# A change to a kernel

A Trainium2 kernel in raw Bass. Each change is traced through the code before it is run; then its result is given, and at the end why.

## The inputs

From the reference program:

~~~python
kernel_name = 'mk_gnn_resnorm_d4_gnn_r16_31a1ea'
~~~

The reference program's inputs, by name, type and shape:

~~~text
x: float32 [3125, 64]
src: int32 [103125]
dst: int32 [103125]
edge_attr_16: float32 [103125, 16]
edge_type_16: int32 [103125]
edge_type_4: int32 [103125]
edge_weight1: float32 [103125, 1]
L0_gnn_We: float32 [16, 64]
L0_gnn_be: float32 [64]
L0_gnn_W1: float32 [64, 64]
L0_gnn_b1: float32 [64]
L0_gnn_W2: float32 [64, 64]
L0_gnn_b2: float32 [64]
L1_gnn_We1: float32 [64, 128]
L1_gnn_as_e1: float32 [8, 16]
L1_gnn_ad_e1: float32 [8, 16]
L1_gnn_b_e1: float32 [128]
L1_gnn_bn1_g: float32 [128]
L1_gnn_bn1_b: float32 [128]
L1_gnn_We2: float32 [128, 256]
L1_gnn_as_e2: float32 [8, 32]
L1_gnn_ad_e2: float32 [8, 32]
L1_gnn_b_e2: float32 [32]
L1_gnn_Wd1: float32 [32, 128]
L1_gnn_as_d1: float32 [8, 16]
L1_gnn_ad_d1: float32 [8, 16]
L1_gnn_b_d1: float32 [128]
L1_gnn_bn2_g: float32 [128]
L1_gnn_bn2_b: float32 [128]
L1_gnn_Wd2: float32 [128, 512]
L1_gnn_as_d2: float32 [8, 64]
L1_gnn_ad_d2: float32 [8, 64]
L1_gnn_b_d2: float32 [64]
L2_gnn_W: float32 [4, 64, 64]
L2_gnn_b: float32 [4, 64]
L2_gnn_w_ih: float32 [192, 64]
L2_gnn_w_hh: float32 [192, 64]
L2_gnn_b_ih: float32 [192]
L2_gnn_b_hh: float32 [192]
L3_gnn_weight: float32 [16, 64, 64]
~~~

## The kernel

This version passes the check below. Parts that the changes do not touch are left out, as marked.

~~~python
from contextlib import ExitStack
import concourse.bass as bass
from concourse import mybir
ALU = mybir.AluOpType
ACT = mybir.ActivationFunctionType
AX = mybir.AxisListType.X
F32 = mybir.dt.float32
I32 = mybir.dt.int32
N, E, D = 3125, 103125, 64
NB = 25
NP = NB * 128
ACW = NP + 128
NT = 806
NTP = 812
SP, SL = 116, 896
K = 13
NG = NT // K
BIG = 1.0e30
CH = [(c, min(512, N - c)) for c in range(0, N, 512)]
CHP = [(c, min(512, NP - c)) for c in range(0, NP, 512)]
class Engine:
    def __init__(self, eng, sem):
        self.e, self.sem, self.n, self.seen = eng, sem, 0, {}
    def wait(self, *tokens):
        for t in tokens:
            if t is None:
                continue
            s, v = t
            if self.seen.get(s.name, 0) < v:
                self.seen[s.name] = v
                self.e.wait_ge(s, v)
    def did(self, ins):
        self.n += 1
        ins.then_inc(self.sem, 1)
        return (self.sem, self.n)
    @property
    def last(self):
        return (self.sem, self.n) if self.n else None
def build(nc, I, out):
    with ExitStack() as ctx:
        ctx.enter_context(nc.allow_non_contiguous_dma(reason="bias columns"))
        def sb(name, shape, dt=F32):
            return ctx.enter_context(nc.sbuf_tensor(name, shape, dt))
        def sem(name):
            return ctx.enter_context(nc.semaphore(name))
        V = Engine(nc.vector, sem("s_dve"))
        A = Engine(nc.scalar, sem("s_act"))
        T = Engine(nc.tensor, sem("s_pe"))
        G = Engine(nc.gpsimd, sem("s_pool"))
        S = Engine(nc.sync, sem("s_sync"))
        ps = [ctx.enter_context(nc.psum_tensor(f"ps{i}", [128, 512], F32)) for i in range(8)]
        bank = [None] * 8
        nsem = [0]
        class Dma:
            def __init__(self, name):
                nsem[0] += 1
                self.sem, self.n = sem(f"d_{name}"), 0
            def start(self, q, dst, src, after=()):
                q.wait(*after)
                q.e.dma_start(dst, src).then_inc(self.sem, 16)
                self.n += 16
                return self.all
            @property
            def all(self):
                return (self.sem, self.n)
        def dram(name, shape, dt=F32):
            return nc.dram_tensor(name, shape, dt).ap()
        ident = sb("ident", [128, 128])
        iota = sb("iota", [128, 128])
        ones = sb("ones", [1, 128])
# ... lines 71 to 82 left out
        ACC = sb("ACC", [128, 8 * SL + 8 * NTP])
        acc4 = ACC[:, 0:4 * ACW].rearrange("p (i n) -> p i n", i=4)
        acc = acc4[:, 0, :]
        accD = sb("accD", [8, ACW])
        wsT = sb("wsT", [128, NTP])
        sdn = sb("sdn", [128, NB, 8])
        idx4 = acc4[:, 1, 0:NT].bitcast(I32)
        idx16 = acc4[:, 1, NT:2 * NT].bitcast(I32)
        ew = acc4[:, 1, 2 * NT:3 * NT]
        R = 8 * K
        trow = sb("trow_s", [8, 3, NT])
        cst = sb("cst_s", [128, 1216])
        hmask, kmask = cst[0:R, 0:8], cst[0:R, 8:8 + K]
        hmT = cst[0:8, 32:32 + R]
        hx = {16: cst[0:8, 160:288], 32: cst[0:8, 288:544], 64: cst[0:8, 544:1056]}
        sel = {32: cst[:, 1056:1088], 64: cst[:, 1088:1152]}
        small = sb("small", [128, 256])
# ... lines 100 to 105 left out
        dl.start(S, xT[0:D, :], I["xT"][:, :])
        G.did(nc.gpsimd.memset(ident[:, :], 0.0))
        G.did(nc.gpsimd.iota(iota[:, :], [[1, 128]], base=0, channel_multiplier=0,
                             allow_small_or_imprecise_dtypes=True))
        G.wait(G.last)
        G.did(nc.gpsimd.affine_select(out=ident[:, :], in_=ident[:, :], compare_op=ALU.not_equal, fill=1.0,
                                      base=0, pattern=[[-1, 128]], channel_multiplier=1))
        t_const = G.last
# ... lines 114 to 118 left out
        V.did(nc.vector.tensor_tensor(out=ns[:, :], in0=dstS[:, 1:SL + 1], in1=dstS[:, 0:SL], op=ALU.is_equal))
        V.did(nc.vector.tensor_tensor(out=ne[:, :], in0=dstS[:, 1:SL + 1], in1=dstS[:, 2:SL + 2], op=ALU.is_equal))
# ... lines 121 to 124 left out
        for i, (a, b) in enumerate(((0, 403), (403, NT))):
            T.did(nc.tensor.matmul(ps[i][:, 0:b - a], ones[0:1, 0:128], brow[:, a:b], start=True, stop=True))
        V.wait(T.last)
        for i, (a, b) in enumerate(((0, 403), (403, NT))):
# ... lines 129 to 131 left out
        bank[0] = bank[1] = V.last
# ... lines 133 to 137 left out
        V.did(nc.vector.tensor_reduce(out=cfl[:, 0:1], in_=ns[:, :], axis=AX, op=ALU.min))
        V.did(nc.vector.tensor_reduce(out=cfl[:, 1:2], in_=ne[:, :], axis=AX, op=ALU.min))
# ... lines 140 to 145 left out
        for k in range(2):
            T.did(nc.tensor.transpose(ps[2][0:8, SP * k:SP * (k + 1)], cb[:, 8 * k:8 * k + 8], ident[0:SP, 0:SP]))
        V.wait(T.last)
        V.did(nc.vector.tensor_copy(frow[:, 0:2, :].rearrange("h a p -> h (a p)"), ps[2][0:8, 0:2 * SP]))
        bank[2] = V.last
        def rv(x):
            return x[:, ::-1]
        def scan(dst, src, back, init):
            V.wait(V.last)
            if back:
                V.did(nc.vector.tensor_tensor_scan(out=rv(dst), data0=rv(ne[:, :]), data1=rv(src), initial=init,
                                                   op0=ALU.mult, op1=ALU.add))
            else:
                V.did(nc.vector.tensor_tensor_scan(out=dst, data0=ns[:, :], data1=src, initial=init,
                                                   op0=ALU.mult, op1=ALU.add))
        def carry(ends, back):
# ... lines 162 to 165 left out
            T.wait(V.last, bank[5], bank[6])
            T.did(nc.tensor.transpose(ps[5][0:1, 0:SP], cmp_, ident[0:SP, 0:SP]))
            V.wait(T.last)
            V.did(nc.vector.tensor_copy(er, ps[5][0:1, 0:SP]))
            V.did(nc.vector.memset(cr[:, SP - 1:SP] if back else cr[:, 0:1], 0.0))
            V.wait(V.last)
            if back:
                V.did(nc.vector.tensor_tensor_scan(out=rv(cr[:, 0:SP - 1]), data0=rv(frow[0:1, 1, 1:SP]),
                                                   data1=rv(er[:, 1:SP]), initial=0.0, op0=ALU.mult, op1=ALU.add))
            else:
                V.did(nc.vector.tensor_tensor_scan(out=cr[:, 1:SP], data0=frow[0:1, 0, 0:SP - 1],
                                                   data1=er[:, 0:SP - 1], initial=0.0, op0=ALU.mult, op1=ALU.add))
            T.wait(V.last)
            T.did(nc.tensor.transpose(ps[6][0:SP, 0:1], cr, ident[0:1, 0:1]))
            V.wait(T.last)
            V.did(nc.vector.tensor_copy(res, ps[6][0:SP, 0:1]))
            bank[5] = bank[6] = V.last
            return res
        def reduce_back(src, a, b):
            scan(a, src, False, 0.0)
            scan(a, src, False, carry(a[:, SL - 1:SL], False))
            V.wait(V.last)
            V.did(nc.vector.tensor_tensor(out=b, in0=a, in1=ne[:, :], op=ALU.mult))
            V.wait(V.last)
            V.did(nc.vector.tensor_tensor(out=a, in0=a, in1=b, op=ALU.subtract))
            scan(b, a, True, 0.0)
            scan(b, a, True, carry(b[:, 0:1], True))
        ws = arena[0:SP, 8000:8000 + SL]
        srcS = arena[0:SP, 4000:4000 + SL].bitcast(I32)
# ... lines 195 to 199 left out
        V.did(nc.vector.tensor_tensor(out=sf, in0=srcS, in1=dstS[:, 1:SL + 1], op=ALU.is_equal))
        V.wait(V.last)
        reduce_back(sf, sa_, sb_)
        V.wait(V.last)
        V.did(nc.vector.tensor_scalar(sb_, sb_, 1.0, None, ALU.max))
        V.wait(V.last)
        V.did(nc.vector.reciprocal(sb_, sb_))
        V.wait(V.last)
        V.did(nc.vector.tensor_tensor(out=ws, in0=sb_, in1=sf, op=ALU.mult))
        V.wait(V.last)
        V.did(nc.vector.tensor_scalar(ws, ws, 1.0, None, ALU.add))
        wv = wsT[:, :].rearrange("p (q c) -> p c q", c=7)
        for c0, m in ((0, 4), (4, 3)):
            k = c0 // 4
            T.wait(V.last, bank[k])
            for c in range(c0, c0 + m):
                T.did(nc.tensor.transpose(ps[k][:, SP * (c - c0):SP * (c - c0) + SP], ws[:, 128 * c:128 * c + 128],
                                          ident[0:SP, 0:SP]))
            V.wait(T.last)
            V.did(nc.vector.tensor_copy(wv[:, c0:c0 + m, :], ps[k][:, 0:SP * m].rearrange("p (c q) -> p c q", q=SP)))
            bank[k] = V.last
        drow = Dma("trow")
# ... lines 222 to 225 left out
        V.did(nc.vector.tensor_tensor(out=whole, in0=ti[:, 0, :], in1=ti[:, 1, :], op=ALU.is_equal))
        V.wait(V.last)
        V.did(nc.vector.tensor_tensor(out=cont, in0=ti[:, 0, :], in1=ti[:, 2, :], op=ALU.is_equal))
        for o in (cont, whole):
            V.wait(V.last)
            V.did(nc.vector.tensor_scalar(o, o, -1.0, BIG, ALU.add, ALU.mult))
        def to_T(dst):
            for b0 in range(0, NB, 4):
                nb = min(4, NB - b0)
                k = (b0 // 4) % 4
                T.wait(V.last, t_const, bank[k])
                for b in range(b0, b0 + nb):
                    T.did(nc.tensor.transpose(ps[k][0:D, 128 * (b - b0):128 * (b - b0) + 128], xn[:, b, :],
                                              ident[:, :]))
                V.wait(T.last, bank[k])
                V.did(nc.vector.tensor_copy(dst[0:D, 128 * b0:128 * (b0 + nb)], ps[k][0:D, 0:128 * nb]))
                bank[k] = V.last
        def layernorm():
            sq = arena[:, 0:NB * D].rearrange("p (b f) -> p b f", f=D)
            mu, var, rs = small[:, 0:NB], small[:, 32:32 + NB], small[:, 64:64 + NB]
            def br(a):
                return a.unsqueeze(2).to_broadcast([128, NB, D])
            V.wait(V.last)
            V.did(nc.vector.tensor_reduce(out=mu, in_=xn[:, :, :], axis=AX, op=ALU.add))
# ... lines 250 to 265 left out
        def add_transposed(src):
            for b0 in range(0, NB, 8):
                nb = min(8, NB - b0)
                k = (b0 // 8) % 4
                T.wait(V.last, t_const, bank[k])
                for b in range(b0, b0 + nb):
                    T.did(nc.tensor.transpose(ps[k][:, D * (b - b0):D * (b - b0) + D], src[0:D, 128 * b:128 * b + 128],
                                              ident[0:D, 0:D]))
                V.wait(T.last)
                V.did(nc.vector.tensor_tensor(out=xn[:, b0:b0 + nb, :], in0=xn[:, b0:b0 + nb, :],
                                              in1=ps[k][:, 0:D * nb].rearrange("p (b f) -> p b f", f=D), op=ALU.add))
                bank[k] = V.last
        def gather_pass(name, table, idx, F, ready, message=None, FA=64, edge=None, pre=None):
# ... lines 279 to 292 left out
            def adds(parts):
                for t0, m, k, done in parts:
                    V.wait(done)
                    for i in range(m):
                        r = nc.vector.value_load(dstT[0:1, t0 + i:t0 + i + 1], min_val=0, max_val=N)
                        a = acc[0:FA, bass.ds(r, 128)]
                        V.wait(V.last)
                        V.did(nc.vector.tensor_tensor(out=a, in0=a, in1=ps[k][0:FA, 128 * i:128 * i + 128],
                                                      op=ALU.add))
                    bank[k] = V.last
            parts = []
            for g in range(NG):
# ... lines 305 to 313 left out
                t_oh = V.did(nc.vector.tensor_tensor(
                    out=oh[b], in0=iota[:, :].unsqueeze(1).to_broadcast([128, K, 128]),
                    in1=rel[:, g * K:(g + 1) * K].unsqueeze(2).to_broadcast([128, K, 128]), op=ALU.is_equal))
                msg, t_msg = message(g, b, gb[b], arrived, o1)
                T.wait(t_oh, t_msg)
                late, parts = parts, []
                for c, (k0, m) in enumerate(chunks):
                    bk = used[0] % 6
                    used[0] += 1
                    if c == 2:
                        adds(late)
                    T.wait(bank[bk])
                    for i in range(m):
                        T.did(nc.tensor.matmul(ps[bk][0:FA, 128 * i:128 * i + 128],
                                               msg[:, k0 + i, :], oh[b][:, k0 + i, :], start=True, stop=True))
                    parts.append((g * K + k0, m, bk, T.last))
                free_g[b] = free_o[b] = T.last
            adds(parts)
        def plain(g, b, gb, arrived, o1):
            return gb, arrived
# ... lines 334 to 336 left out
        dw.start(S, We[0:16, :], I["L0_gnn_We"][:, :])
        dw.start(S, We[16:17, :], I["L0_gnn_be"].unsqueeze(0))
        dw.start(S, W1, I["L0_gnn_W1"][:, :])
        dw.start(S, W2, I["L0_gnn_W2"][:, :])
        dw.start(S, b1, I["L0_gnn_b1"].unsqueeze(1))
        dw.start(S, b2, I["L0_gnn_b2"].unsqueeze(0))
        V.wait(dl.all)
        V.did(nc.vector.tensor_copy(acc[0:D, 0:NP], xT[0:D, :]))
# ... lines 345 to 355 left out
        def gine(g, b, gb, arrived, o1):
# ... lines 357 to 359 left out
            for k in range(K):
                T.did(nc.tensor.matmul(ps[6 + k // 8][:, 64 * (k % 8):64 * (k % 8) + 64],
                                       ea[b][:, 128 * k:128 * k + 128], We, start=True, stop=True))
            st["ea"][b] = T.last
            V.wait(T.last, arrived, st["m"][b])
# ... lines 365 to 380 left out
        V.wait(V.last)
        V.did(nc.vector.tensor_tensor_scan(out=cum, data0=onz, data1=deg, initial=0.0, op0=ALU.mult, op1=ALU.add))
        V.wait(V.last)
        V.did(nc.vector.tensor_tensor(out=cum, in0=cum, in1=deg, op=ALU.subtract))
        T.wait(V.last, bank[7])
        for b in range(NB):
            T.did(nc.tensor.matmul(ps[7][:, b:b + 1], cum[:, 128 * b:128 * b + 128], onz[:, 0:1],
                                   start=True, stop=True))
        V.wait(T.last)
        V.did(nc.vector.tensor_copy(start[:, :], ps[7][:, 0:NB]))
        bank[7] = V.last
        for i, (c, w) in enumerate(CHP):
            k = i % 2
            T.wait(bank[k], V.last)
            T.did(nc.tensor.matmul(ps[k][0:D, 0:w], W1, acc[0:D, c:c + w], start=True, stop=True))
            A.wait(T.last)
            bank[k] = A.did(nc.scalar.activation(xT[0:D, c:c + w], ps[k][0:D, 0:w], ACT.Gelu, bias=b1))
        for b0 in range(0, NB, 8):
# ... lines 399 to 401 left out
            for b in range(b0, b0 + nb):
                o = ps[k][:, D * (b - b0):D * (b - b0) + D]
                T.did(nc.tensor.matmul(o, xT[0:D, 128 * b:128 * b + 128], W2, start=True, stop=False))
                T.did(nc.tensor.matmul(o, ones[0:1, 0:128], b2, start=False, stop=True))
            V.wait(T.last)
            bank[k] = V.did(nc.vector.tensor_tensor(out=xn[:, b0:b0 + nb, :], in0=xn[:, b0:b0 + nb, :],
                                                    in1=ps[k][:, 0:D * nb].rearrange("p (b f) -> p b f", f=D),
                                                    op=ALU.add))
        layernorm()
        to_T(xT)
        def gat(name, kin, C, W_in, as_in, ad_in, dst):
            HC = 8 * C
            RW = HC + 8
            na = HC // 128
            w = wl[0:kin, 0:HC]
            av, dv = wl[:, 512:512 + HC], wl[:, 1024:1024 + HC]
            d = Dma(name + "_w")
            S.wait(T.last, A.last, V.last)
            d.start(S, w, W_in[:, :])
            d.start(S, av, as_in.rearrange("h c -> (h c)").partition_broadcast(128))
            d.start(S, dv, ad_in.rearrange("h c -> (h c)").partition_broadcast(128))
            ht = dram(name + "_h", (NP, RW))
            dtb = dram(name + "_d", (NP, 8))
            hb = [arena[:, j * RW:(j + 1) * RW] for j in range(4)]
            pr = [arena[:, 4 * RW + j * HC:4 * RW + (j + 1) * HC] for j in range(4)]
            dt = [Dma(f"{name}_t{j}") for j in range(4)]
            wr = [None] * 4
            V.wait(d.all, V.last)
            A.wait(V.last)
            for b in range(NB):
                j = b % 4
                T.wait(V.last if b == 0 else None, A.last if b == 0 else None, d.all, bank[j])
                T.did(nc.tensor.matmul(ps[j][:, 0:HC], xT[0:kin, 128 * b:128 * b + 128], w, start=True, stop=True))
                A.wait(T.last, wr[j])
                ta = A.did(nc.scalar.activation(hb[j][:, 8:RW], ps[j][:, 0:HC], ACT.Copy))
                bank[j] = ta
                V.wait(ta, wr[j])
                for k, vec in ((0, av), (1, dv)):
                    V.wait(V.last)
                    V.did(nc.vector.tensor_tensor(out=pr[j], in0=hb[j][:, 8:RW], in1=vec, op=ALU.mult))
                    V.wait(V.last)
                    V.did(nc.vector.tensor_reduce(out=sdn[:, b, :] if k else hb[j][:, 0:8],
                                                  in_=pr[j].rearrange("p (h c) -> p h c", h=8),
                                                  axis=AX, op=ALU.add))
                wr[j] = dt[j].start(S, ht[128 * b:128 * b + 128, :], hb[j], after=(ta, V.last))
            dt[0].start(S, dtb.rearrange("(b p) h -> p b h", p=128), sdn[:, :, :])
            G.wait(*[x.all for x in dt], dz.all, V.last)
            sc = Dma(name + "_sc")
            for b in range(NB):
                rows = min(128, N - 128 * b)
                nc.gpsimd.indirect_dma_start(
                    out=edge_d, out_offset=bass.IndirectOffsetOnAxis(ap=start[0:rows, b:b + 1], axis=0),
                    in_=sdn[0:rows, b, :], in_offset=None).then_inc(sc.sem, 16)
                sc.n += 16
            ini = small[0:SP, 128:136]
            nc.gpsimd.indirect_dma_start(out=ini, out_offset=None, in_=dtb,
                                         in_offset=bass.IndirectOffsetOnAxis(ap=first[:, 0:1], axis=0)
                                         ).then_inc(sc.sem, 16)
            sc.n += 16
            Bf = ACC[0:SP, 0:8 * SL]
            ed = Bf.rearrange("p (j h) -> p j h", h=8)
            t_ed = Dma(name + "_ed")
            t_ed.start(S, Bf, edge_d.rearrange("(p j) h -> p (j h)", p=SP), after=(sc.all,))
            V.wait(t_ed.all, sc.all)
            for h in range(8):
                V.did(nc.vector.tensor_tensor_scan(out=ed[:, :, h], data0=ns[:, :], data1=ed[:, :, h],
                                                   initial=ini[:, h:h + 1], op0=ALU.mult, op1=ALU.add))
            UT = ACC[:, 8 * SL:8 * SL + 8 * NTP]
            stv = UT.rearrange("p (q c h) -> p c h q", c=7, h=8)
            sdt_d = dram(name + "_sdt", (128, 8 * NTP))
            n = 0
            for h in range(8):
                for c0, m in ((0, 4), (4, 3)):
                    k = n % 4
                    T.wait(bank[k], V.last)
                    for c in range(c0, c0 + m):
                        T.did(nc.tensor.transpose(ps[k][:, SP * (c - c0):SP * (c - c0) + SP],
                                                  ed[:, 128 * c:128 * c + 128, h], ident[0:SP, 0:SP]))
                    o, i = stv[:, c0:c0 + m, h, :], ps[k][:, 0:SP * m].rearrange("p (c q) -> p c q", q=SP)
                    if n % 2:
                        A.wait(T.last, t_ed.all)
                        bank[k] = A.did(nc.scalar.activation(o, i, ACT.Copy))
                    else:
                        V.wait(T.last)
                        bank[k] = V.did(nc.vector.tensor_copy(o, i))
                    n += 1
            t_sd = Dma(name + "_sdw")
            t_sd.start(S, sdt_d, UT, after=(A.last, V.last))
            V.wait(t_sd.all, T.last)
            V.did(nc.vector.memset(ACC[:, 0:na * ACW], 0.0))
            V.did(nc.vector.memset(accD[:, :], 0.0))
            V.did(nc.vector.memset(cf[:, :, :], -BIG))
            V.did(nc.vector.memset(nsx[:, :, 128:129], 0.0))
            sg = [sem(f"g{j}_{name}") for j in range(3)]
            sl_ = [sem(f"l{j}_{name}") for j in range(2)]
            gb = [pool[:, j * K * RW:(j + 1) * K * RW].rearrange("p (k f) -> p k f", f=RW) for j in range(3)]
            o0 = 3 * K * RW
            oh = pool[:, o0:o0 + K * 128].rearrange("p (k f) -> p k f", f=128)
            t_oh = [None] * K
            free_g = [None] * 3
            free_l = [None, None]
            rdy = {}
            S.wait(t_sd.all)
            A.wait(V.last)
            def onehot(g, k, used):
                A.wait(used)
                A.did(nc.scalar.activation(oh[:, k, :], iota[:, :], ACT.Abs, scale=-1.0,
                                           bias=rel[:, g * K + k:g * K + k + 1]))
                A.wait(A.last)
                t_oh[k] = A.did(nc.scalar.activation(oh[:, k, :], oh[:, k, :], ACT.Relu, scale=-1.0,
                                                     bias=onec[:, 0:1]))
            def issue(g):
                b, b3 = g % 2, g % 3
                G.wait(free_g[b3])
                for k in range(K):
                    t = g * K + k
                    nc.gpsimd.indirect_dma_start(
                        out=gb[b3][:, k, :], out_offset=None, in_=ht,
                        in_offset=bass.IndirectOffsetOnAxis(ap=srcT[:, t:t + 1], axis=0)).then_inc(sg[b3], 16)
                S.wait(free_l[b])
                S.e.dma_start(dr[:, b, :], I["dstR"][g, :, :]).then_inc(sl_[b], 16)
                S.e.dma_start(sdl[:, b, :], sdt_d[:, R * g:R * g + R]).then_inc(sl_[b], 16)
            def chain(g):
                b, b3 = g % 2, g % 3
                arrived = (sg[b3], 16 * K * (g // 3 + 1))
                loaded = (sl_[b], 32 * (g // 2 + 1))
                V.wait(loaded)
                V.did(nc.vector.tensor_tensor(out=nsx[:, b, 0:128], in0=dr[:, b, 1:129], in1=dr[:, b, 0:128],
                                              op=ALU.is_equal))
                V.did(nc.vector.tensor_tensor(out=eqf[:, b, :], in0=dr[:, b, 1:129],
                                              in1=dr[:, b, 0:1].to_broadcast([R, 128]), op=ALU.is_equal))
                V.wait(V.last)
                V.did(nc.vector.tensor_scalar(pnx[:, b, :], nsx[:, b, 0:128], -1.0, BIG, ALU.add, ALU.mult))
                V.did(nc.vector.tensor_scalar(eqf[:, b, :], eqf[:, b, :], -1.0, BIG, ALU.add, ALU.mult))
                yield
                sv = gb[b3][:, :, 0:8]
                e2 = et[:, b, :]
                e3 = e2.rearrange("p (k h) -> p k h", h=8)
                V.wait(arrived)
                V.did(nc.vector.tensor_tensor(out=e3, in0=sv, in1=sdl[:, b, :].rearrange("p (k h) -> p k h", h=8),
                                              op=ALU.add))
                free_l[b] = V.last
                V.wait(V.last)
                V.did(nc.vector.scalar_tensor_tensor(out=e2, in0=e2, scalar=0.2, in1=e2, op0=ALU.mult, op1=ALU.max))
                T.wait(V.last, bank[6])
                T.did(nc.tensor.transpose(ps[6][0:R, 0:128], e2, ident[:, :]))
                yield
                fw, t1, ml = fwx[:, 0, :], fwx[:, 1, :], fwx[:, 2, :]
                nef = nsx[:, b, 1:129]
                V.wait(T.last, V.last)
                V.did(nc.vector.tensor_tensor_scan(out=fw, data0=pnx[:, b, :], data1=ps[6][0:R, 0:128], initial=-BIG,
                                                   op0=ALU.add, op1=ALU.max))
                bank[6] = V.last
                yield
                V.wait(V.last)
                V.did(nc.vector.tensor_tensor(out=t1, in0=fw, in1=nef, op=ALU.mult))
                V.did(nc.vector.tensor_scalar(lm[:, 0:8], hmask, fw[:, 127:128], None, ALU.mult))
                yield
                V.wait(V.last)
                V.did(nc.vector.tensor_tensor(out=t1, in0=fw, in1=t1, op=ALU.subtract))
                V.wait(V.last)
                V.did(nc.vector.tensor_tensor_scan(out=rv(ml), data0=rv(nef), data1=rv(t1), initial=0.0,
                                                   op0=ALU.mult, op1=ALU.add))
                yield
                V.wait(V.last)
                V.did(nc.vector.tensor_scalar(lm[:, 8:16], hmask, ml[:, 0:1], None, ALU.mult))
                T.wait(V.last, bank[7])
                for j in range(2):
                    T.did(nc.tensor.matmul(ps[7][0:8, 16 * j:16 * j + K], lm[:, 8 * j:8 * j + 8], kmask,
                                           start=True, stop=True))
                yield
                c0, c1 = cf[:, b, :], cf[:, 1 - b, :]
                r0 = rrow[:, :]
                V.wait(T.last, V.last)
                V.did(nc.vector.tensor_copy(c0[:, 0:1], c1[:, K:K + 1]))
                V.did(nc.vector.tensor_tensor_scan(out=c0[:, 1:K + 1], data0=whole[:, g * K:g * K + K],
                                                   data1=ps[7][0:8, 0:K], initial=c1[:, K:K + 1],
                                                   op0=ALU.add, op1=ALU.max))
                V.wait(V.last)
                V.did(nc.vector.tensor_tensor(out=r0, in0=c0[:, 0:K], in1=cont[:, g * K:g * K + K], op=ALU.add))
                V.wait(V.last)
                V.did(nc.vector.tensor_tensor(out=r0, in0=r0, in1=ps[7][0:8, 16:16 + K], op=ALU.max))
                yield
                V.wait(V.last)
                V.did(nc.vector.tensor_tensor(out=r0, in0=c0[:, 0:K], in1=r0, op=ALU.subtract))
                V.wait(V.last)
                V.did(nc.vector.tensor_scalar(r0, r0, 0.0, None, ALU.min))
                gxb = gxs[:, b, :]
                A.wait(V.last)
                A.did(nc.scalar.activation(gxb, r0, ACT.Exp))
                T.wait(V.last)
                T.did(nc.tensor.matmul(ps[7][0:R, 64:64 + K], hmT, c0[:, 0:K], start=True, stop=True))
                T.wait(A.last)
                for i in range(na):
                    T.did(nc.tensor.matmul(ps[7][:, 128 + 16 * i:128 + 16 * i + K], hx[C][:, 128 * i:128 * i + 128],
                                           gxb, start=True, stop=True))
                yield
                V.wait(T.last)
                V.did(nc.vector.scalar_tensor_tensor(out=junk[:, :], in0=ps[7][0:R, 64:64 + K], scalar=1.0, in1=kmask,
                                                     op0=ALU.mult, op1=ALU.mult, accum_out=cfc[:, 0:1]))
                V.did(nc.vector.tensor_copy(
                    gex[:, b, 0:na, :],
                    ps[7][:, 128:128 + 16 * na].rearrange("p (i k) -> p i k", k=16)[:, :, 0:K]))
                bank[7] = V.last
                V.wait(V.last)
                V.did(nc.vector.scalar_tensor_tensor(out=ml, in0=eqf[:, b, :], scalar=cfc[:, 0:1], in1=ml,
                                                     op0=ALU.add, op1=ALU.max))
                T.wait(V.last, bank[6])
                T.did(nc.tensor.transpose(ps[6][:, 0:R], ml, ident[0:R, 0:R]))
                yield
                V.wait(T.last)
                V.did(nc.vector.tensor_tensor(out=e2, in0=e2, in1=ps[6][:, 0:R], op=ALU.subtract))
                bank[6] = V.last
                A.wait(V.last)
                A.did(nc.scalar.activation(e2, e2, ACT.Exp))
                yield
                V.wait(A.last)
                V.did(nc.vector.tensor_tensor(out=sv, in0=e3, in1=wsT[:, g * K:g * K + K].unsqueeze(2)
                                              .to_broadcast([128, K, 8]), op=ALU.mult))
                yield
                V.wait(V.last)
                gv = gb[b3][:, :, 8:RW].rearrange("p k (h c) -> p k h c", h=8)
                V.did(nc.vector.tensor_tensor(out=gv, in0=gv, in1=sv.unsqueeze(3).to_broadcast([128, K, 8, C]),
                                              op=ALU.mult))
                rdy[g] = V.last
                yield
            def add(t, b, k, fb, db, do, done):
                r = nc.vector.value_load(dstT[0:1, t:t + 1], min_val=0, max_val=N)
                a1 = acc4[:, 0:na, bass.ds(r, 1)]
                d1 = accD[:, bass.ds(r, 1)]
                V.wait(V.last)
                V.did(nc.vector.tensor_tensor(out=a1, in0=a1, in1=gex[:, b, 0:na, k:k + 1], op=ALU.mult))
                V.did(nc.vector.tensor_tensor(out=d1, in0=d1, in1=gxs[:, b, k:k + 1], op=ALU.mult))
                V.wait(V.last, done)
                aw = acc4[:, 0:na, bass.ds(r, 128)]
                dw_ = accD[:, bass.ds(r, 128)]
                V.did(nc.vector.tensor_tensor(out=aw, in0=aw, in1=ps[fb][:, 0:128 * na].rearrange(
                    "p (i c) -> p i c", i=na), op=ALU.add))
                V.did(nc.vector.tensor_tensor(out=dw_, in0=dw_, in1=ps[db][0:8, do:do + 128], op=ALU.add))
                bank[fb] = bank[db] = V.last
            def products(g):
                b, b3 = g % 2, g % 3
                T.wait(rdy[g])
                late = []
                for k in range(K):
                    t = g * K + k
                    if na < 4:
                        fb = db = t % 6
                        do = 128 * na
                    else:
                        fb, db, do = t % 4, 4 + t % 2, 0
                    T.wait(bank[fb], bank[db], t_oh[k])
                    for i in range(na):
                        T.did(nc.tensor.matmul(ps[fb][:, 128 * i:128 * i + 128],
                                               gb[b3][:, k, 8 + 128 * i:136 + 128 * i], oh[:, k, :],
                                               start=True, stop=True))
                    T.did(nc.tensor.matmul(ps[db][0:8, do:do + 128], gb[b3][:, k, 0:8], oh[:, k, :],
                                           start=True, stop=True))
                    late.append((t, b, k, fb, db, do, T.last))
                    if g + 1 < NG:
                        onehot(g + 1, k, T.last)
                    if k == K - 1:
                        free_g[b3] = T.last
                    if len(late) > 1:
                        add(*late.pop(0))
                    yield
                add(*late.pop(0))
            for k in range(K):
                onehot(0, k, None)
            issue(0)
            for g in range(NG + 1):
                if g + 1 < NG:
                    issue(g + 1)
                live = ([products(g - 1)] if g else []) + ([chain(g)] if g < NG else [])
                while live:
                    for x in list(live):
                        if next(x, 0) == 0:
                            live.remove(x)
            V.wait(V.last)
            V.did(nc.vector.tensor_scalar(accD[:, 0:NP], accD[:, 0:NP], 1e-16, None, ALU.add))
            V.wait(V.last)
            V.did(nc.vector.reciprocal(accD[:, 0:NP], accD[:, 0:NP]))
            T.wait(V.last)
            n = 0
            for c, w_ in CHP:
                for i in range(na):
                    k = n % 4
                    n += 1
                    T.wait(bank[k])
                    T.did(nc.tensor.matmul(ps[k][:, 0:w_], hx[C][:, 128 * i:128 * i + 128], accD[:, c:c + w_],
                                           start=True, stop=True))
                    V.wait(T.last)
                    a = acc4[:, i, c:c + w_]
                    bank[k] = V.did(nc.vector.tensor_tensor(out=a, in0=a, in1=ps[k][:, 0:w_], op=ALU.mult))
            if dst is None:
                return
            d = Dma(name + "_b")
            S.wait(V.last)
            d.start(S, small[0:C, 0:1], dst[1].unsqueeze(1))
            T.wait(V.last)
            V.wait(d.all)
            for j, (c, w_) in enumerate(CHP):
                k = 4 + j % 2
                T.wait(bank[k])
                for i in range(na):
                    T.did(nc.tensor.matmul(ps[k][0:C, 0:w_], sel[C], acc4[:, i, c:c + w_], start=(i == 0),
                                           stop=(i == na - 1)))
                V.wait(T.last)
                bank[k] = V.did(nc.vector.tensor_scalar(dst[0][0:C, c:c + w_], ps[k][0:C, 0:w_], 0.125,
                                                        small[0:C, 0:1], ALU.mult, ALU.add))
        nsx = sb("nsx", [R, 2, 129])
        pnx = sb("pnx", [R, 2, 128])
        eqf = sb("eqf", [R, 2, 128])
        dr = sb("dr", [R, 2, 130], I32)
        sdl = sb("sdl", [128, 2, R])
        et = sb("et", [128, 2, R])
        fwx = sb("fwx", [R, 3, 128])
        lm = sb("lm", [R, 16])
        cf = sb("cf", [8, 2, K + 1])
        rrow = sb("rrow", [8, K])
        gxs = sb("gxs", [8, 2, K])
        gex = sb("gex", [128, 2, 4, K])
        junk = sb("junk", [R, K])
        cfc = sb("cfc", [R, 1])
        onec = sb("onec", [128, 1])
        V.did(nc.vector.memset(onec[:, :], 1.0))
        def batchnorm(b_in, g_in, bb_in, name):
            d = Dma(name)
            p = small[:, 0:8]
            part = small[:, 16:41]
            S.wait(V.last)
            for j, x in enumerate((b_in, g_in, bb_in)):
                d.start(S, p[:, j:j + 1], x.unsqueeze(1))
            V.wait(d.all, V.last)
            v = acc[:, 0:N]
            o = xT[:, 0:N]
            V.did(nc.vector.tensor_scalar(v, v, p[:, 0:1], None, ALU.add))
            V.wait(V.last)
            V.did(nc.vector.tensor_reduce(out=part, in_=v.rearrange("p (b n) -> p b n", b=25), axis=AX, op=ALU.add))
            V.wait(V.last)
            V.did(nc.vector.tensor_reduce(out=p[:, 3:4], in_=part, axis=AX, op=ALU.add))
            V.wait(V.last)
            V.did(nc.vector.tensor_scalar(p[:, 3:4], p[:, 3:4], 1.0 / N, None, ALU.mult))
            V.wait(V.last)
            V.did(nc.vector.tensor_scalar(v, v, p[:, 3:4], None, ALU.subtract))
            V.wait(V.last)
            V.did(nc.vector.tensor_tensor(out=o, in0=v, in1=v, op=ALU.mult))
            V.wait(V.last)
            V.did(nc.vector.tensor_reduce(out=part, in_=o.rearrange("p (b n) -> p b n", b=25), axis=AX, op=ALU.add))
            V.wait(V.last)
            V.did(nc.vector.tensor_reduce(out=p[:, 4:5], in_=part, axis=AX, op=ALU.add))
            V.wait(V.last)
            V.did(nc.vector.tensor_scalar(p[:, 4:5], p[:, 4:5], 1.0 / N, 1e-5, ALU.mult, ALU.add))
            A.wait(V.last)
            A.did(nc.scalar.activation(p[:, 5:6], p[:, 4:5], ACT.Sqrt))
            V.wait(A.last)
            V.did(nc.vector.reciprocal(p[:, 5:6], p[:, 5:6]))
            V.wait(V.last)
            V.did(nc.vector.tensor_tensor(out=p[:, 5:6], in0=p[:, 5:6], in1=p[:, 1:2], op=ALU.mult))
            V.did(nc.vector.memset(xT[:, N:NP], 0.0))
            V.wait(V.last)
            A.wait(V.last)
            A.did(nc.scalar.activation(o, v, ACT.Relu, bias=p[:, 2:3], scale=p[:, 5:6]))
            V.wait(A.last)
        L = "L1_gnn_"
# ... lines 767 to 779 left out
        V.did(nc.vector.scalar_tensor_tensor(out=idx4, in0=srcT[:, :], scalar=4.0, in1=idx4,
                                             op0=ALU.mult, op1=ALU.add))
        V.did(nc.vector.scalar_tensor_tensor(out=idx16, in0=srcT[:, :], scalar=16.0, in1=idx16,
                                             op0=ALU.mult, op1=ALU.add))
# ... lines 784 to 793 left out
        dg.start(S, bhh, I["L2_bhh"][:, :])
        dg.start(S, bt, I["L2_gnn_b"].rearrange("t e -> (t e)").unsqueeze(0))
        V.wait(dg.all)
        V.did(nc.vector.tensor_tensor(out=brz, in0=bih[:, 0:2], in1=bhh[:, 0:2], op=ALU.add))
        def table(name, wts, width, bias):
# ... lines 799 to 805 left out
            for b in range(NB):
                j = b % 4
                for i, c in enumerate(range(0, width, 512)):
# ... lines 809 to 811 left out
                    T.did(nc.tensor.matmul(ps[k][:, 0:w], xT[0:D, 128 * b:128 * b + 128], wts[:, c:c + w],
                                           start=True, stop=bias is None))
                    if bias is not None:
                        T.did(nc.tensor.matmul(ps[k][:, 0:w], ones[0:1, 0:128], bias[:, c:c + w],
                                               start=False, stop=True))
                    if i:
                        V.wait(T.last, wr[j])
                        bank[k] = V.did(nc.vector.tensor_copy(hb[j][:, c:c + w], ps[k][:, 0:w]))
                    else:
                        A.wait(T.last, wr[j])
                        bank[k] = A.did(nc.scalar.activation(hb[j][:, c:c + w], ps[k][:, 0:w], ACT.Copy))
# ... lines 823 to 826 left out
        for stp in range(5):
# ... lines 828 to 831 left out
            for i, (c, w) in enumerate(CHP):
# ... lines 833 to 835 left out
                pr, pz, pi, ph = (ps[4 * j + q][0:D, 0:w] for q in range(4))
                T.wait(V.last if i == 0 else None, A.last if i == 0 else None, *[bank[4 * j + q] for q in range(4)])
                for q, o in ((0, pr), (1, pz)):
                    T.did(nc.tensor.matmul(o, wih[:, 64 * q:64 * q + 64], a, start=True, stop=False))
                    T.did(nc.tensor.matmul(o, whh[:, 64 * q:64 * q + 64], h, start=False, stop=True))
                T.did(nc.tensor.matmul(pi, wih[:, 128:192], a, start=True, stop=True))
                T.did(nc.tensor.matmul(ph, whh[:, 128:192], h, start=True, stop=True))
                r, z, n = r_[:, j, 0:w], z_[:, j, 0:w], n_[:, j, 0:w]
                A.wait(T.last, V.last)
# ... lines 845 to 872 left out
        def normed(g, b, gb, arrived, o1):
            V.wait(arrived)
            V.did(nc.vector.tensor_tensor(out=gb, in0=gb, in1=ew[:, g * K:(g + 1) * K].unsqueeze(2)
                                          .to_broadcast([128, K, D]), op=ALU.mult))
            return gb, V.last
        gather_pass("l3", tb.rearrange("n (t e) -> (n t) e", e=D), idx16, D, (*rd, V.last, T.last), normed)
        V.wait(V.last)
        V.did(nc.vector.tensor_scalar(acc[0:D, 0:NP], acc[0:D, 0:NP], 0.0, None, ALU.max))
        add_transposed(acc)
        layernorm()
# ... lines 883 to 887 left out
def kernel(**inputs):
# ... lines 889 to 894 left out
    def pad(v, n, fill=0):
        return np.concatenate([v, np.full((n - v.shape[0],) + v.shape[1:], fill, v.dtype)])
    def lay_t(v, fill=0):
        return pad(v, NT * 128, fill).reshape(NT, 128).T
# ... lines 899 to 936 left out
    aps = {k[2:]: nc.dram_tensor(k, v.shape, mybir.dt.from_np(v.dtype), kind="ExternalInput").ap()
           for k, v in arr.items()}
    out = nc.dram_tensor("o", (N, D), F32, kind="ExternalOutput").ap()
# ... lines 940 to 943 left out
~~~

## The check

Each version is built for the chip and then run in the instruction-level simulator with its race detector on. The run must end, and the outputs must be finite and agree with the reference within bounds. A version can fail by a data race, a semaphore race, a deadlock, NaN or inf, wrong values, a read of memory that it has not written, or a refusal by the build. The simulator fills memory that was never written with NaN and refuses most reads of bytes that still belong to an earlier tile.

## Change 1, to the kernel above

~~~diff
--- before.py
+++ after.py
@@ -500,6 +500,7 @@
             t_oh = [None] * K
             free_g = [None] * 3
             free_l = [None, None]
+            last_add = [V.last]
             rdy = {}
             S.wait(t_sd.all)
             A.wait(V.last)
@@ -544,35 +545,35 @@
                 V.wait(V.last)
                 V.did(nc.vector.scalar_tensor_tensor(out=e2, in0=e2, scalar=0.2, in1=e2, op0=ALU.mult, op1=ALU.max))
                 T.wait(V.last, bank[6])
-                T.did(nc.tensor.transpose(ps[6][0:R, 0:128], e2, ident[:, :]))
+                tk = T.did(nc.tensor.transpose(ps[6][0:R, 0:128], e2, ident[:, :]))
                 yield
                 fw, t1, ml = fwx[:, 0, :], fwx[:, 1, :], fwx[:, 2, :]
                 nef = nsx[:, b, 1:129]
-                V.wait(T.last, V.last)
-                V.did(nc.vector.tensor_tensor_scan(out=fw, data0=pnx[:, b, :], data1=ps[6][0:R, 0:128], initial=-BIG,
+                V.wait(tk)
+                tv = V.did(nc.vector.tensor_tensor_scan(out=fw, data0=pnx[:, b, :], data1=ps[6][0:R, 0:128], initial=-BIG,
                                                    op0=ALU.add, op1=ALU.max))
-                bank[6] = V.last
-                yield
-                V.wait(V.last)
-                V.did(nc.vector.tensor_tensor(out=t1, in0=fw, in1=nef, op=ALU.mult))
+                bank[6] = tv
+                yield
+                V.wait(tv)
+                tv = V.did(nc.vector.tensor_tensor(out=t1, in0=fw, in1=nef, op=ALU.mult))
                 V.did(nc.vector.tensor_scalar(lm[:, 0:8], hmask, fw[:, 127:128], None, ALU.mult))
                 yield
-                V.wait(V.last)
+                V.wait(tv)
                 V.did(nc.vector.tensor_tensor(out=t1, in0=fw, in1=t1, op=ALU.subtract))
                 V.wait(V.last)
-                V.did(nc.vector.tensor_tensor_scan(out=rv(ml), data0=rv(nef), data1=rv(t1), initial=0.0,
+                tv = V.did(nc.vector.tensor_tensor_scan(out=rv(ml), data0=rv(nef), data1=rv(t1), initial=0.0,
                                                    op0=ALU.mult, op1=ALU.add))
                 yield
-                V.wait(V.last)
+                V.wait(tv)
                 V.did(nc.vector.tensor_scalar(lm[:, 8:16], hmask, ml[:, 0:1], None, ALU.mult))
                 T.wait(V.last, bank[7])
                 for j in range(2):
-                    T.did(nc.tensor.matmul(ps[7][0:8, 16 * j:16 * j + K], lm[:, 8 * j:8 * j + 8], kmask,
+                    tk = T.did(nc.tensor.matmul(ps[7][0:8, 16 * j:16 * j + K], lm[:, 8 * j:8 * j + 8], kmask,
                                            start=True, stop=True))
                 yield
                 c0, c1 = cf[:, b, :], cf[:, 1 - b, :]
                 r0 = rrow[:, :]
-                V.wait(T.last, V.last)
+                V.wait(tk)
                 V.did(nc.vector.tensor_copy(c0[:, 0:1], c1[:, K:K + 1]))
                 V.did(nc.vector.tensor_tensor_scan(out=c0[:, 1:K + 1], data0=whole[:, g * K:g * K + K],
                                                    data1=ps[7][0:8, 0:K], initial=c1[:, K:K + 1],
@@ -580,23 +581,24 @@
                 V.wait(V.last)
                 V.did(nc.vector.tensor_tensor(out=r0, in0=c0[:, 0:K], in1=cont[:, g * K:g * K + K], op=ALU.add))
                 V.wait(V.last)
-                V.did(nc.vector.tensor_tensor(out=r0, in0=r0, in1=ps[7][0:8, 16:16 + K], op=ALU.max))
-                yield
-                V.wait(V.last)
+                tv = V.did(nc.vector.tensor_tensor(out=r0, in0=r0, in1=ps[7][0:8, 16:16 + K], op=ALU.max))
+                T.wait(tv)
+                tk = T.did(nc.tensor.matmul(ps[7][0:R, 64:64 + K], hmT, c0[:, 0:K], start=True, stop=True))
+                yield
+                V.wait(tv)
                 V.did(nc.vector.tensor_tensor(out=r0, in0=c0[:, 0:K], in1=r0, op=ALU.subtract))
                 V.wait(V.last)
                 V.did(nc.vector.tensor_scalar(r0, r0, 0.0, None, ALU.min))
                 gxb = gxs[:, b, :]
                 A.wait(V.last)
-                A.did(nc.scalar.activation(gxb, r0, ACT.Exp))
-                T.wait(V.last)
-                T.did(nc.tensor.matmul(ps[7][0:R, 64:64 + K], hmT, c0[:, 0:K], start=True, stop=True))
-                T.wait(A.last)
+                ta = A.did(nc.scalar.activation(gxb, r0, ACT.Exp))
+                yield
+                T.wait(ta)
                 for i in range(na):
-                    T.did(nc.tensor.matmul(ps[7][:, 128 + 16 * i:128 + 16 * i + K], hx[C][:, 128 * i:128 * i + 128],
+                    tk = T.did(nc.tensor.matmul(ps[7][:, 128 + 16 * i:128 + 16 * i + K], hx[C][:, 128 * i:128 * i + 128],
                                            gxb, start=True, stop=True))
                 yield
-                V.wait(T.last)
+                V.wait(tk)
                 V.did(nc.vector.scalar_tensor_tensor(out=junk[:, :], in0=ps[7][0:R, 64:64 + K], scalar=1.0, in1=kmask,
                                                      op0=ALU.mult, op1=ALU.mult, accum_out=cfc[:, 0:1]))
                 V.did(nc.vector.tensor_copy(
@@ -607,19 +609,19 @@
                 V.did(nc.vector.scalar_tensor_tensor(out=ml, in0=eqf[:, b, :], scalar=cfc[:, 0:1], in1=ml,
                                                      op0=ALU.add, op1=ALU.max))
                 T.wait(V.last, bank[6])
-                T.did(nc.tensor.transpose(ps[6][:, 0:R], ml, ident[0:R, 0:R]))
-                yield
-                V.wait(T.last)
+                tk = T.did(nc.tensor.transpose(ps[6][:, 0:R], ml, ident[0:R, 0:R]))
+                yield
+                V.wait(tk)
                 V.did(nc.vector.tensor_tensor(out=e2, in0=e2, in1=ps[6][:, 0:R], op=ALU.subtract))
                 bank[6] = V.last
                 A.wait(V.last)
-                A.did(nc.scalar.activation(e2, e2, ACT.Exp))
-                yield
-                V.wait(A.last)
-                V.did(nc.vector.tensor_tensor(out=sv, in0=e3, in1=wsT[:, g * K:g * K + K].unsqueeze(2)
+                ta = A.did(nc.scalar.activation(e2, e2, ACT.Exp))
+                yield
+                V.wait(ta)
+                tv = V.did(nc.vector.tensor_tensor(out=sv, in0=e3, in1=wsT[:, g * K:g * K + K].unsqueeze(2)
                                               .to_broadcast([128, K, 8]), op=ALU.mult))
                 yield
-                V.wait(V.last)
+                V.wait(tv)
                 gv = gb[b3][:, :, 8:RW].rearrange("p k (h c) -> p k h c", h=8)
                 V.did(nc.vector.tensor_tensor(out=gv, in0=gv, in1=sv.unsqueeze(3).to_broadcast([128, K, 8, C]),
                                               op=ALU.mult))
@@ -629,7 +631,7 @@
                 r = nc.vector.value_load(dstT[0:1, t:t + 1], min_val=0, max_val=N)
                 a1 = acc4[:, 0:na, bass.ds(r, 1)]
                 d1 = accD[:, bass.ds(r, 1)]
-                V.wait(V.last)
+                V.wait(last_add[0])
                 V.did(nc.vector.tensor_tensor(out=a1, in0=a1, in1=gex[:, b, 0:na, k:k + 1], op=ALU.mult))
                 V.did(nc.vector.tensor_tensor(out=d1, in0=d1, in1=gxs[:, b, k:k + 1], op=ALU.mult))
                 V.wait(V.last, done)
@@ -638,7 +640,7 @@
                 V.did(nc.vector.tensor_tensor(out=aw, in0=aw, in1=ps[fb][:, 0:128 * na].rearrange(
                     "p (i c) -> p i c", i=na), op=ALU.add))
                 V.did(nc.vector.tensor_tensor(out=dw_, in0=dw_, in1=ps[db][0:8, do:do + 128], op=ALU.add))
-                bank[fb] = bank[db] = V.last
+                bank[fb] = bank[db] = last_add[0] = V.last
             def products(g):
                 b, b3 = g % 2, g % 3
                 T.wait(rdy[g])
@@ -662,10 +664,12 @@
                         onehot(g + 1, k, T.last)
                     if k == K - 1:
                         free_g[b3] = T.last
-                    if len(late) > 1:
+                    if len(late) > (1 if na == 4 else 2):
                         add(*late.pop(0))
                     yield
-                add(*late.pop(0))
+                while late:
+                    add(*late.pop(0))
+                    yield
             for k in range(K):
                 onehot(0, k, None)
             issue(0)
~~~

### Trace

1. The diff, hunk by hunk.
 - Hunk 1 adds the list `last_add = [V.last]` after the memsets.
 - Hunk 2 gives chain segments 2 to 6 private tokens `tk` and `tv` in place of `T.last` and `V.last`. It touches PSUM banks 6 and 7, `fwx`, `lm` and `s_dve`/`s_pe` waits.
 - Hunk 3 moves the `hmT` matmul into segment 7 and adds a `yield` after the `gxb` Exp. It touches bank 7, `cf`, `rrow` and `gxs`.
 - Hunk 4 uses private tokens for the `ml` transpose, the `e2` Exp and `sv`. It touches bank 6, `et` and `gb`.
 - Hunks 5 and 6 make `add` wait on `last_add[0]` and update it. They touch `ACC`, `accD`, `gex` and `gxs`.
 - Hunk 7 lets two adds stay late when `na < 4`, and drains the tail with yields. It touches banks 0 to 5.

2. Names and Python. `tk`, `tv` and `ta` are locals of the `chain` generator, assigned before each use: the loops over `range(2)` and `range(na)` run at least once. `last_add` is a list mutated by index, so closure scoping is sound. `next(x, 0) == 0` is false for a bare `yield`, so extra yields only lengthen a generator. `chain` has 13 segments now. `products` has 13, plus two tail segments for `na` 1 or 2, or one for `na` 4. The `while live` loop drains both before round g+1, so no two chains overlap.

3. Can a wait deadlock? Every token that the change adds comes from an earlier `did` in emission order, and none names a later instruction. Each engine's count is raised only by that engine. The Trainium skill (PSUM page) describes the VectorE queue as strict FIFO, and matmuls as completing in program order, so a count of n identifies the first n instructions. No cycle and no ambiguous increment arises.

4. Segments 2 to 4. In segment 2 the unchanged `V.wait(V.last)` after the `e3` add covers `nsx`, `pnx` and `eqf` of segment 1. T then transposes `e2` into bank 6 after `T.wait(V.last, bank[6])`. Segment 3 has `V.wait(tk)`, so the scan sees both `pnx` and `ps[6]`. Could a products matmul emitted between matter? It writes banks 0 to 5 only (`t % 6`, or `t % 4` and `4 + t % 2`), so excluding it is harmless. Segment 4 waits `tv`, the scan that wrote `fw`. The unwaited newer V instructions are an add's `aw` and `dw_`, which write `ACC` and `accD`. They share nothing with `fwx`.

5. Segment 4 sets `tv` on the `t1` product and then writes `lm[:, 0:8]`, which `tv` does not cover. Does anything read `lm` too soon? Segment 5 waits `tv` and reads `fw` and `t1`, not `lm`; its next `V.wait(V.last)` covers `lm` too. In segment 6 `T.wait(V.last, bank[7])` covers both halves before the matmuls. The write to `lm` itself follows the previous chain's segment 7 wait on the matmuls that read it. Closed.

6. The DRAIN warning on the VectorE page says a same-engine read after write needs a semaphore. Checking the remaining pairs:
 - `ml` scan to `lm[:, 8:16]`: `V.wait(tv)`.
 - `r0` max to `r0` subtract: `V.wait(tv)`.
 - `cfc` accumulator to the `ml` update: the kept `V.wait(V.last)`.
 - `sv` to `gv`: `V.wait(tv)`.
 - `c1[:, K:K+1]`, written in the previous chain, lies below counts already waited there.
 - For g = 0 it is the `-BIG` memset, below the token waited in segment 2.
 None is exposed.

7. Moved `hmT` matmul. It writes `ps[7][0:R, 64:77]` while V has read `ps[7][0:8, 0:13]` and `16:29`. Would it collide in bank 7? `T.wait(tv)` names the last of those V reads, and the scan before it is also complete. It reads `c0[:, 0:K]`, written by the copy and scan before `tv`. V's segment 8 reads `c0` as well, which is read against read, and touches no PSUM. Its `start=True` clears bits, but every bank 7 matmul is a single group with start and stop, so no accumulated sum is lost.

8. `gxs` and the new yield. A writes `gxs[:, b, :]` after `A.wait(V.last)`. The former readers are the adds of group g-2, all earlier on V, and the g-2 expansion matmuls, which V waited through `tk`. In segment 9 `T.wait(ta)` precedes the matmuls reading `gxb`. In segment 10 `V.wait(tk)` covers these and the earlier `hmT` matmul on the same engine. Intervening onehot activations use `oh`, and intervening matmuls use banks 0 to 5. The next chain's overwrite of `rrow` follows A's read through V waiting `tk` after T waited `ta`. The next reuse of `cf[:, b]` likewise follows the `hmT` read.

9. Segments 10 to 12. `gex[:, b]` is overwritten at g while products(g-1) reads the other half. Readers in products(g-2) ended at their own `V.wait(V.last, done)`. The `ml` transpose waits V and `bank[6]`, the scan's token. `e2` is reduced after `V.wait(tk)`, exponentiated after `A.wait(V.last)`, and read after `V.wait(ta)`. `rdy[g] = V.last` still names `gv`, and `T.wait(rdy[g])` guards the products.

10. The `add` wait. The first add sees `last_add[0]` equal to the last memset, hence `ACC` and `accD` are zeroed. Later windows at `r` may overlap the previous 128-column window. `last_add[0]` is taken after `dw_`, so both previous additions have finished before `a1` and `d1` are multiplied. Is `gex`/`gxs` of the group ready? `gex` was waited within its chain, and `gxs` was waited through `ta` then `tk`. The second wait, `V.wait(V.last, done)`, orders the multiplies before the window additions and the matmuls before the PSUM reads.

11. Lateness, `na < 4`. At k = 0 and 1 nothing is added; k = 2 adds 0; k = 12 adds 10; the tail adds 11 and 12. Matmul t needs `bank[t % 6]` from add t-6, while only t-1 and t-2 are pending. At the next group all are drained. For `na` = 4, after each step only t is pending; matmul t+1 uses `db = 4 + (t+1) % 2`, whose former user t-1 was already added. Columns reach 128·2+128 = 384 of 512 for `na` = 2. The tuple carries `b`, so tail adds read the right halves.

12. DMA reuse. `free_l[b]` is still the `e3` add token, after the reads of `dr`. `free_g[b3]` is still the last matmul token of its group. Round g issues g+1, which reuses the slot of g-2, finished in round g-1. The longer tail touches no `gb`. After the loops, `V.wait(V.last)` covers every remaining add before `accD` is read. Parts of helpers such as `carry` and `table` are left out and do not decide these accesses.

13. Weighing: no fault was found in the printed lines. The riskiest new access is the `hmT` matmul into bank 7, just behind V's reads of that bank, closed by `T.wait(tv)`. Next is the relaxed read-modify-write in `add`, closed by `last_add[0] = V.last` after `dw_`. Arithmetic and its order within `ACC` are unchanged. The forecast is a pass.

Verdict before the run: it passes the check (chance of passing: 93 in 100).

### Result

The version passed the check.

## Why change 1 passed

A near version failed with a data race:

~~~text
PsumBankConflict: PSUM bank conflict (core 0): PE WRITE(ps4) and the earlier DVE READ(ps4) both use PSUM bank 4, partitions 0-31, and nothing orders them: the earlier instruction is DVE instruction #15774 and engine PE is only synchronized with DVE instructions through #15770.
Prior Instruction I-105770 : DVE TensorTensor out=[dt.float32@accD_set:R[DVE_tmp_105765][[3328, 8], [1, 128]]] in=[dt.float32@accD_set:R[DVE_tmp_105765][[3328, 8], [1, 128]], dt.float32@ps4_set:[[512, 8], [1, 128]]] op=AluOpType.add  update:S[s_dve]++1
[cut]
~~~

From that version to this one:

~~~diff
--- before.py
+++ after.py
@@ -665,5 +665,5 @@
                     if k == K - 1:
                         free_g[b3] = T.last
-                    if len(late) > 2:
+                    if len(late) > (1 if na == 4 else 2):
                         add(*late.pop(0))
                     yield
~~~

The easiest place to break is how long adds are held back when `na` is 4. There `fb, db, do = t % 4, 4 + t % 2, 0` leaves the denominator only banks 4 and 5. The code decides the rule: `T.wait(bank[fb], bank[db], t_oh[k])` protects a bank only if the add that last used it is already emitted, because `add` sets `bank[fb] = bank[db] = last_add[0] = V.last`. With `if len(late) > (1 if na == 4 else 2)`, matmul t follows the add of t-2, so the wait names the right read.

With `> 2`, nothing is added at k = 0 or 1. The matmul of k = 2 reuses the denominator bank of k = 0 while that add is still unemitted, and `bank[db]` holds an older token. The message shows this kind of pair: a PE write to ps4 against the DVE add of ps4 into `accD`, #15774, with PE ordered only through #15770. Each add passes four DVE instructions through `V.did`, so one missing add is the likely gap; the message does not name k. The write could also replace sums not yet added.

For `na < 4`, six rotating banks leave room for two pending adds. The Trainium skill's PSUM page makes access by two engines to one bank and quadrant at the same time a hardware error, which unordered accesses can run into.

The trace in hindsight. The forecast was right. Step 11 decided it: for `na` = 4 only t stays pending, and the former user of the denominator bank, t-1 for matmul t+1, is already added. Step 13 ranked the `hmT` matmul as riskiest, while the near version broke at the threshold step 11 had closed. The pass settles, in the simulator, the doubts about the private tokens, the `hmT` move and `last_add`. No step rested on left-out lines or a guess; a chip was not run.

To carry over. When a change delays the consumers of rotating PSUM banks, compare the number pending with the smallest rotation in every shape branch, here two `db` banks for `na` = 4, and check that the reader's token is stored before the next write's wait is emitted.
